# A change to a kernel

A Trainium2 kernel in raw Bass. Each change is traced through the code before it is run; then its result is given, and at the end why.

## The inputs

From the reference program:

~~~python
kernel_name = 'mk_adaln_attn_ffn_d1_seqx_r8_b8c92d'
~~~

The reference program's inputs, by name, type and shape:

~~~text
x: float32 [128, 32, 512]
cond_128: float32 [128, 128]
fside_S_0: float32 [32]
L0_cond_W0: float32 [128, 128]
L0_cond_b0: float32 [128]
L0_cond_W1: float32 [128, 128]
L0_cond_b1: float32 [128]
L0_cond_W2: float32 [128, 8]
L0_cond_b2: float32 [8]
L0_cond_weight: float32 [8, 32, 32, 1]
L0_cond_bias_k: float32 [8, 32]
L0_attn_in_proj_w: float32 [10304, 512]
L0_attn_conv_weight: float32 [6144, 4]
L0_attn_conv_bias: float32 [6144]
L0_attn_dt_bias: float32 [64]
L0_attn_A_log: float32 [64]
L0_attn_D: float32 [64]
L0_attn_norm_weight: float32 [4096]
L0_attn_out_proj_w: float32 [512, 4096]
L0_cond2_weight: float32 [32, 8, 9]
L0_cond2_c_weight: float32 [32, 128]
L0_ffn_qweight: int32 [8, 512, 16]
L0_ffn_lut4: float32 [512, 16]
L0_ffn_lut8: float32 [512, 256]
L0_ffn_bias: float32 [512]
~~~

## The kernel

This version passes the check below. Parts that the changes do not touch are left out, as marked.

~~~python
from contextlib import ExitStack
import concourse.bass as bass
from concourse import mybir
F32 = mybir.dt.float32
F32R = mybir.dt.float32r
I32 = mybir.dt.int32
U8 = mybir.dt.uint8
ALU = mybir.AluOpType
ACT = mybir.ActivationFunctionType
AX = mybir.AxisListType
ds = bass.ds
P = 128
NB, L, DM = 128, 32, 512
TOK = NB * L
BLK = 512
NBLK = TOK // BLK
TT = BLK // P
BT = P // L
KC = DM // P
H, HP, NS, G = 64, 64, 128, 8
INNER = H * HP
GN = G * NS
CONV = INNER + 2 * GN
HG = H // G
GI = INNER // G
CT = GI // P
# ... lines 27 to 31 left out
NIT = G * NBLK
# ... lines 33 to 35 left out
R = 4
NQ = (KW - 1 + R - 1) // R + 1
# ... lines 38 to 40 left out
NCBQ = KW * R
# ... lines 42 to 45 left out
NCV = 2 + CT
NPJ_ALL = NCV + CT
NWC = NCV + CT + KC
SEGB = TT * HG * L // 512
# ... lines 50 to 66 left out
class Places:
    def __init__(self, nc, at, end):
        self.nc, self.at, self.end = nc, at, end
    def take(self, name, shape, dt=F32):
        self.at = (self.at + 31) // 32 * 32
        t = self.nc.alloc_sbuf_tensor_at(name, shape, dt, offset=self.at)
# ... lines 73 to 79 left out
        self.at = (self.at + 31) // 32 * 32
# ... lines 81 to 88 left out
def weight_rows(a, n, g):
    if n >= NPJ_ALL:
        return a["L0_attn_out_proj_w"].rearrange("(m r) i -> r m i", r=R)[n - NPJ_ALL, :, ds(g * GI, GI)]
    first = ([2 * INNER + g * NS, 2 * INNER + GN + g * NS] + [INNER + g * GI + c * P for c in range(CT)]
             + [g * GI + c * P for c in range(CT)])
    return a["L0_attn_in_proj_w"][ds(first[n], P), :]
def mix_part(nc, a, sh, ctx):
    def sem(name):
        return ctx.enter_context(nc.semaphore(name))
    sb = Places(nc, sh.stage_at, sh.wot_at).take
# ... lines 99 to 124 left out
    ht = [Places(nc, sh.gy_at, sh.gy_at + HT_BYTES).take("ht_out", [P, 2, KC, BLK], F32R), sh.ht]
    over_segr = Places(nc, sh.segr_at, sh.segr_at + 4 * 2 * TT * HG * L)
    leaf = [over_segr.take(f"leaf4_{n}", [P, DM]) for n in range(3)]
    sp_e = over_segr.take("sp_e", [P, 2 * TT * H])
    raw = [nc.alloc_sbuf_tensor_at(f"raw{n}", [P, DM], F32, offset=TOP + 4 * DM * (2 * n + 1)) for n in range(NPJ_ALL)]
# ... lines 130 to 142 left out
    p_mlp, p_wdt = sh.bank[4:6]
    p_h = sh.bank[2:4] + sh.bank[0:2]
    p_agg = sh.bank[0:2]
    p_dt = sh.bank[6:8]
# ... lines 147 to 151 left out
    s_exp = sem("s1_experts_loaded")
# ... lines 153 to 185 left out
    sh.s_mixed = s_lo
    sh.s_turned = s_wps
# ... lines 188 to 193 left out
    def high_of(n):
        if n < NPJ_ALL:
            return sh.wt[:, n, 0, :, :].rearrange("p k c -> p (k c)"), sh.bank[TURN[n]][:, :]
        k = n - NPJ_ALL
        return sh.wot[:, 0, :, k * P:(k + 1) * P], sh.bank[TURN[n]][:, :].rearrange("p (c d) -> p c d", c=CT)
# ... lines 199 to 203 left out
    def copy_block(copy, c, lo, hi):
        rows = slice(c * L, (c + 1) * L)
# ... lines 206 to 209 left out
    def act_copy(act):
        return lambda dst, src: act.activation(dst, src, ACT.Copy)
    def by_position(plane):
        return plane.rearrange("p t (w s k) -> p t w k s", s=8, k=4)
    def sync_part(sp):
# ... lines 215 to 221 left out
        def load_x(j, u):
            sp.dma_start(xb[u][:, :, :], x_blk[ds(j, 1)].rearrange("o p t d -> p (o t) d")).then_inc(s_x[u], 16)
        for n in range(5):
            sp.dma_start(raw_chunk(n), weight_rows(a, n, 0)).then_inc(s_rawin[n], 16)
        for u in range(2):
            sp.sem_inc(s_hst[u], 16)
# ... lines 228 to 236 left out
        for s in range(R):
# ... lines 238 to 297 left out
    def tensor_part(pe):
        def turn(n):
# ... lines 300 to 305 left out
            for k in range(KC):
                ins = pe.transpose(sh.bank[TURN[n]][:, k * P:(k + 1) * P], raw_chunk(n)[:, k * P:(k + 1) * P], sh.ident[:, :])
# ... lines 308 to 335 left out
        pe.wait_ge(s_exp, 32)
# ... lines 337 to 446 left out
    def scalar_part(act):
        act.dma_start(cw[:, :], a["L0_cond2_c_weight"]).then_inc(s_cond, 16)
        act.dma_start(b2[:, :], a["L0_cond_b2"].partition_broadcast(NB)).then_inc(s_net[2], 16)
        act.dma_start(bias_k[:, :], a["L0_cond_bias_k"]).then_inc(s_exp, 16)
        act.dma_start(experts[:, :], a["L0_cond_weight"].rearrange("k o i u -> k (o i u)")).then_inc(s_exp, 16)
# ... lines 452 to 454 left out
        def weight_high(n):
            act.wait_ge(s_wps, n + 1)
            dst, src = high_of(n)
            act.activation(dst, src, ACT.Copy).then_inc(s_whi, 1)
# ... lines 459 to 478 left out
        act.activation(sh.mask_gtr[:, :], sh.mask_gt[:, :], ACT.Copy).then_inc(s_neg, 1)
# ... lines 480 to 496 left out
        def high(j, k):
# ... lines 498 to 500 left out
            act.activation(ht[j % 2][:, 0, k, :], p_h[k][:, :], ACT.Copy).then_inc(s_hi, 1)
        def low_plane(b):
            act.activation(sh.low_bits[:, b, :, :].rearrange("p t (w k s) -> p t w k s", s=8, k=4), by_position(bits[:, b, :, :]),
                           ACT.Copy).then_inc(s_plane, 1)
        for jj in range(NBLK // 2):
# ... lines 506 to 519 left out
            else:
                act.wait_ge(s_pe, 9)
                act.activation(wdt_t[:, 0, :, :].rearrange("p k h -> p (k h)"), p_wdt[:, 0:KC * H], ACT.Copy).then_inc(s_act, 1)
# ... lines 523 to 526 left out
                act.activation(sh.mask0[:, :, :].rearrange("p t (w k s) -> p t w k s", s=8, k=4), by_position(bits[:, 0, :, :]), ACT.Copy,
# ... lines 528 to 542 left out
            if jj == 2:
                act.wait_ge(s_bits, 4)
                act.activation(sh.hi[:, :, :].rearrange("p t (w k s) -> p t w k s", s=8, k=4), by_position(bits[:, 4, :, :]),
                               ACT.Copy).then_inc(s_plane, 1)
# ... lines 547 to 560 left out
    def vector_part(dve):
# ... lines 562 to 569 left out
        def make_lut_differences(lut):
            pair = lut[:, :, :].rearrange("p t (c u) -> p t c u", u=2).bitcast(I32)
            dve.tensor_tensor(pair[:, :, :, 1], pair[:, :, :, 1], pair[:, :, :, 0], ALU.bitwise_xor).then_inc(s_lutx, 1)
# ... lines 573 to 585 left out
        dve.sem_inc(s_lo, KC)
# ... lines 587 to 596 left out
        dve.tensor_scalar(att[:, :], att[:, :], erec[:, :], None, ALU.mult).then_inc(s_dve, 1)
# ... lines 598 to 629 left out
        dve.tensor_reduce(sh.mask_le[:, :], sh.mask_cb[:, :].rearrange("p (c l) -> p l c", l=L), axis=AX.X,
# ... lines 631 to 657 left out
        def decode(jj):
            def pair(n, dst, done=0):
                if NW4 * jj + done:
                    dve.wait_ge(s_w4, NW4 * jj + done)
                dve.tensor_scalar(dst.bitcast(I32), sh.mask0[:, jj, :], lut4[:, jj, 2 * n + 1:2 * n + 2].bitcast(I32),
                                  lut4[:, jj, 2 * n:2 * n + 1].bitcast(I32), ALU.bitwise_and, ALU.bitwise_xor).then_inc(s_w4, 1)
            def join(b, dst, src, done):
                if jj == 0:
                    dve.wait_ge(s_plane, b + 1)
                dve.wait_ge(s_w4, NW4 * jj + done)
                dve.copy_predicated(dst, sh.low_bits[:, b, jj, :], src).then_inc(s_w4, 1)
# ... lines 669 to 673 left out
            la, (lb, lc, ld) = w4[:, jj, :], [x[:, :] for x in leaf]
            pair(0, la)
            pair(1, lb)
# ... lines 677 to 680 left out
            pair(2, lc)
# ... lines 682 to 685 left out
            join(1, la, lb, 2)
            pair(3, ld)
            next_low(1)
            pair(4, lb, 4)
            join(1, lc, ld, 5)
            pair(5, ld, 7)
            next_low(2)
            join(2, la, lc, 7)
# ... lines 694 to 697 left out
            pair(6, lc, 9)
            join(1, lb, ld, 8)
            if jj < OT - 1:
                next_low(3)
            pair(7, ld, 11)
# ... lines 703 to 705 left out
            join(1, lc, ld, 12)
            if jj == 2:
                dve.wait_ge(s_neg, 3)
                dve.tensor_scalar(sh.neg_a[:, :], sh.neg_a[:, :], -1.0, None, ALU.mult).then_inc(s_neg, 1)
            join(2, lb, lc, 13)
            if jj < OT - 1:
                next_low(5)
            join(3, la, lb, 14)
# ... lines 714 to 725 left out
def attend_part(nc, a, sh, ctx):
    def sem(name):
        return ctx.enter_context(nc.semaphore(name))
    place = Places(nc, next_place(nc), RAW_AT)
    sb = place.take
    sh.stage_at = place.at
    stage = [sb(f"stage{n}", [P, DM]) for n in range(NSTAGE)]
    wt, ht, acc = sh.wt, sh.ht, sh.acc
    sh.wot_at = place.at
    wot = sb("wot", [P, 2, CT, DM], F32R)
    sh.wnext_at = place.at
    wnext = sb("wnext", [P, 2, 2, DM], F32R)
    cvw = sb("cvw", [P, NCV, TAPS])
    cvb = sb("cvb", [P, NCV])
    dsk = sb("dsk", [P, CT])
    nw = sb("nw", [P, CT])
    xc, z, y = sh.xc, sh.z, sh.y
    adt = sb("adt", [P, TT, HG])
    adts = sb("adts", [P, 2, TT * HG], F32R)
    rv = sb("rv", [P, TT])
    r = sb("r", [P, TT])
    here = sb("here", [P, DM], U8)
    warm = sb("warm", [P, 1])
    ssum = sb("ssum", [P, TT])
    gy_at = sh.gy_at = place.skip_to_line_of(sh.wot_at)
    gy = sb("gy", [P, CT, 2, BLK], F32R)
    sh.segr_at = place.skip_to_line_of(sh.mask_gtr_at)
# ... lines 753 to 763 stand in the diff
    bank = sh.bank
    XT, SEG, CB, OUT, SSQ, NEXT = (4, 5, 6, 7), (4, 5), 3, (5, 6, 7, 4), 3, (5, 6)
    scanned = sh.low_banks
    s_raw = [sem(f"s2_raw{u}") for u in range(2)]
    s_nps = sem("s2_nps")
    s_nhi = sem("s2_nhi")
    s_nlo = sem("s2_nlo")
    s_nst = sem("s2_nst")
    s_wt = [sem(f"s2_wt{n}") for n in range(NCV + CT)]
    s_wot = sem("s2_wot")
    sh.s_wt, sh.s_wot = s_wt, s_wot
    s_cvp = sem("s2_conv_params")
    s_dnp = sem("s2_d_norm_params")
    s_ht = sem("s2_ht")
    s_accin = sem("s2_accin")
    s_xin = [sem(f"s2_xin{t}") for t in range(TT)]
    s_xsort = sem("s2_x_sorted")
    s_accst = sh.s_accst
    s_proj = sem("s2_proj")
    s_tap = sem("s2_tap")
    s_cvstep = sem("s2_cvstep")
    s_conv = sem("s2_conv")
    s_silu = sem("s2_silu")
    s_z = sem("s2_z")
    s_adt = sem("s2_adt")
    s_segr = sem("s2_segr")
    s_seg = sem("s2_seg")
    s_exp = sem("s2_exp")
    s_xt = sem("s2_xt")
# ... lines 793 to 799 stand in the diff
    s_uhi = sem("s2_uhi")
    s_ulo = sem("s2_ulo")
    s_sq = sem("s2_sq")
    s_sqsum = sem("s2_sqsum")
    s_sqturn = sem("s2_squares_turned")
    s_ssq = sem("s2_ssq")
    s_rv = sem("s2_rv")
    s_r = sem("s2_r")
    s_out = sem("s2_out")
    s_acc = sem("s2_acc")
    s_w8 = sem("s2_w8")
    s_w8go = sem("s2_w8_operands_ready")
    NCP, NDP = 6, 3
    NPJ = NCV + CT
    cw = a["L0_attn_conv_weight"]
    cb = a["L0_attn_conv_bias"].rearrange("(c o) -> c o", o=1)
    d_v = a["L0_attn_D"].rearrange("(g c u) -> u g c", g=G, u=2)
    nw_v = a["L0_attn_norm_weight"].rearrange("(g c p) -> g p c", g=G, p=P)
    def load_conv_params(g, queue):
        for lo, n, c0 in ((0, 1, INNER + g * NS), (1, 1, INNER + GN + g * NS), (2, CT, g * GI)):
            queue.dma_start(cvw[:, lo:lo + n, :], cw[ds(c0, n * P), :].rearrange("(c p) k -> p c k", p=P)).then_inc(s_cvp, 16)
            queue.dma_start(cvb[:, lo:lo + n], cb[ds(c0, n * P), :].rearrange("(c p) o -> p (c o)", p=P)).then_inc(s_cvp, 16)
    def first_params(sp):
        sp.sem_inc(s_accst, 16)
        sp.sem_inc(s_ht, 16)
        load_conv_params(0, sp)
        load_d_norm(0, sp)
    sh.first_params = first_params
    def load_d_norm(g, queue):
        for u in range(2):
            queue.dma_start(dsk[u * HP:(u + 1) * HP, :], d_v[u, ds(g, 1), :].to_broadcast([HP, CT])).then_inc(s_dnp, 16)
        queue.dma_start(nw[:, :], nw_v[ds(g, 1)].rearrange("o p c -> p (o c)")).then_inc(s_dnp, 16)
    def sync_part(sp):
# ... lines 833 to 841 left out
        def step(g, j, last, first=False):
# ... lines 843 to 853 left out
            if turn:
                for n in range(NPJ - 1):
                    sp.wait_ge(s_proj, NPJ * it + n + 1)
                    sp.dma_start(wt[:, n, :, :, :].rearrange("p a k n -> p (a k n)").bitcast(F32),
                                 sh.wt_d[ds(g, 1), n].rearrange("o p n -> p (o n)")).then_inc(s_wt[n], 16)
                    if n == NCV:
                        sp.wait_ge(s_conv, NCV * (it + 1))
                        load_conv_params(nxt, sp)
            if over:
                sp.wait_ge(s_proj, NPJ * it + 7)
                sp.dma_start(sh.w4_nat[:, :, :].rearrange("p t i -> p (t i)"), sh.w4_d).then_inc(sh.s_w, 16)
                x2p_v = sh.acc_d.rearrange("(j b i) (s m) -> j s i b m", b=BLK // L, i=L, s=R)
                for h in range(2):
                    bs = slice(h * BLK // L // 2, (h + 1) * BLK // L // 2)
                    for s in range(R):
                        sp.dma_start(sh.x2p0[s * L:(s + 1) * L, bs, 1:1 + P], x2p_v[0, s, :, bs, :]).then_inc(sh.s_x2p[0][h], 16)
                sp.dma_start(sh.x2_0[:, :, :, :].rearrange("p t r m -> p t (r m)"), acc_v[0]).then_inc(sh.s_x2[0], 16)
            if not last:
                sp.wait_ge(s_nlo, 2 * it + 2)
                for u, n in enumerate(next_chunks(j)):
                    sp.dma_start(sh.wt_d[ds(g, 1), n].rearrange("o p n -> p (o n)"),
# ... lines 875 to 880 left out
                    sp.wait_ge(s_ulo, CT * it + t + 1)
                    sp.dma_start(z[:, t, :], x_v[j, :, t, :]).then_inc(s_xin[t], 16)
            if over:
                sp.dma_start(sh.ctx_all[:, :], sh.ctxb_d.rearrange("b o -> (b o)").partition_broadcast(P)).then_inc(sh.s_par, 16)
                sp.dma_start(sh.bias[:, :], a["L0_ffn_bias"].partition_broadcast(P)).then_inc(sh.s_par, 16)
            if turn:
                n = NPJ - 1
                sp.wait_ge(s_nst, 32 * it + 64)
                sp.dma_start(wt[:, n, :, :, :].rearrange("p a k n -> p (a k n)").bitcast(F32),
                             sh.wt_d[ds(g, 1), n].rearrange("o p n -> p (o n)")).then_inc(s_wt[n], 16)
                sp.wait_ge(s_u, CT * (it + 1))
                load_d_norm(nxt, sp)
                sp.wait_ge(s_out, TT * (it + 1))
                for k in range(KC):
                    sp.dma_start(wot[:, :, :, k * P:(k + 1) * P].rearrange("p a c n -> p (a c) n").bitcast(F32),
                                 sh.wt_d[ds(g, 1), NPJ + k].rearrange("o p (a n) -> p (o a) n", n=P)).then_inc(s_wot, 16)
            sp.wait_ge(s_acc, TT * it + 2 * TT)
            sp.dma_start(acc_v[j], acc[:, :, :]).then_inc(s_accst, 16)
        sp.sem_inc(s_nst, 32)
        sp.wait_ge(sh.s_turned, NWC)
        for j in range(NBLK):
            step(0, j, False, first=True)
        with sp.Fori(1, G - 1) as g:
            for j in range(NBLK):
                step(g, j, False)
        for j in range(NBLK):
# ... lines 907 to 922 stand in the diff
        v = sh.gmask[:, :].rearrange("p (q o) -> p q o", o=CG)
        for n, (base, step, cm) in enumerate(((0, -CG, 1), (CG - 1, CG, -1))):
            pool.wait_ge(sh.s_mask, n + 2)
            pool.affine_select(out=v, in_=v, compare_op=ALU.is_ge, fill=0.0, base=base,
# ... lines 927 to 936 stand in the diff
            for q in range(NQ):
                for r_out in range(R):
                    k = R * q + s - r_out
                    if 0 <= k < KW:
                        pool.tensor_tensor(sh.cbq[rows, q, r_out, :].rearrange("p (g o) -> p g o", o=CG),
                                           sh.cbn[rows, :, k].unsqueeze(1).to_broadcast([L, L // CG, CG]), same,
# ... lines 943 to 953 stand in the diff
        root(NIT - 1)
    def tensor_part(pe):
        def attend(g, j, prepare):
            it = NBLK * g + j
            def project(n):
                pe.wait_ge(s_wt[n], 16 * g + 16)
                pb = bank[PROJ_BANK[n]]
                for q, (l, rr) in enumerate(PASSES):
                    for k in range(KC):
                        ins = pe.matmul(pb[:, :], wt[:, n, l, k, :], ht[:, rr, k, :],
                                        start=(q == 0 and k == 0), stop=(q == 2 and k == KC - 1))
                ins.then_inc(s_proj, 1)
            def turn_x(t):
                for c in range(CT):
                    ins = pe.transpose(bank[XT[t]][:, c * P:(c + 1) * P], xc[:, 2 + c, t * P:(t + 1) * P], sh.ident[:, :])
                ins.then_inc(s_xt, 1)
            def scan(c):
                for t in range(TT):
                    for u in range(2):
                        h = 2 * c + u
                        for b in range(BT):
                            rows = slice(b * L, (b + 1) * L)
                            ins = pe.matmul(scanned[u * HP:(u + 1) * HP, b, (c * TT + t) * L:(c * TT + t + 1) * L],
                                            dtx[rows, t, h * HP:(h + 1) * HP], m[rows, t, h, :], start=True, stop=True)
                return ins
            pe.wait_ge(s_ht, 16 * it + 16)
            for n in range(NCV):
                if n == 0:
                    pe.wait_ge(s_y, CT * it + CT)
                elif n >= 3:
                    pe.wait_ge(s_conv, NCV * it + n - 2)
                project(n)
            pe.wait_ge(s_wot, 16 * KC * g + 16 * KC)
            pe.wait_ge(s_silu, NCV * it + 2)
            pe.wait_ge(s_rv, it + 1)
            for t in range(TT):
                for b in range(BT):
                    cols = slice(t * P + b * L, t * P + (b + 1) * L)
                    ins = pe.matmul(bank[CB][b * L:(b + 1) * L, t * L:(t + 1) * L], xc[:, 0, cols], xc[:, 1, cols],
                                    start=True, stop=True)
            ins.then_inc(s_cb, 1)
            pe.wait_ge(s_segr, 2 * it + 4)
            pe.wait_ge(s_acc, TT * it + TT)
            for q in range(SEGB):
                for half in range(2):
                    ins = pe.matmul(bank[SEG[q]][:, :], sh.mask_gtr[:, :],
                                    segr[:, half, q * 2 * HG:(q + 1) * 2 * HG, :].rearrange("p h l -> p (h l)"),
                                    start=(half == 0), stop=(half == 1))
                ins.then_inc(s_seg, 1)
            for c in range(CT - 2):
                pe.wait_ge(s_conv, NCV * it + 4 + c)
                project(NCV + c)
            pe.wait_ge(s_silu, NCV * it + NCV)
            pe.wait_ge(s_exp, SEGB * it + SEGB)
            for t in range(TT):
                turn_x(t)
            pe.wait_ge(s_conv, NCV * it + NCV)
            project(NCV + CT - 2)
            for u in range(2 if prepare else 0):
                pe.wait_ge(s_raw[u], 16 * it + 16)
                pe.wait_ge(s_dtx, TT * it + 2 + u)
# ... lines 1015 to 1021 stand in the diff
                ins = scan(c)
            ins.then_inc(s_yp, 1)
            project(NCV + CT - 1)
            if prepare:
                pe.wait_ge(s_nlo, 2 * it + 2)
            for c in range(CT):
                if c == CT - 1:
                    pe.wait_ge(s_y, CT * it + 2 * CT)
                    pe.wait_ge(s_sqsum, (CT - 1) * (it + 1))
                    for t in range(TT):
                        ins = pe.transpose(bank[SSQ][:, t * P:(t + 1) * P], y[:, 0, t * P:(t + 1) * P], sh.ident[:, :])
                    ins.then_inc(s_sqturn, 1)
                pe.wait_ge(s_ulo, CT * it + c + 1)
                for t in range(TT):
                    if c == 0 and OUT[t] == PROJ_BANK[NCV + CT - 1]:
                        pe.wait_ge(s_z, CT * it + 2 * CT)
                    for q, (l, rr) in enumerate(PASSES):
                        ins = pe.matmul(bank[OUT[t]][:, :], gy[:, c, l, t * P:(t + 1) * P], wot[:, rr, c, :],
                                        start=(c == 0 and q == 0), stop=(c == CT - 1 and q == 2))
                    if c == CT - 1:
                        ins.then_inc(s_out, 1)
        with pe.Fori(0, G - 1) as g:
            with pe.Fori(0, NBLK) as j:
                attend(g, j, True)
        with pe.Fori(0, NBLK) as j:
            attend(G - 1, j, False)
        pe.wait_ge(s_y, CT * NIT + CT)
        pe.wait_ge(sh.s_cbq, NCBQ)
        pe.wait_ge(sh.s_halo, 2)
        pe.wait_ge(sh.s_x2p[0][0], 16 * R)
        for t in range(2):
            conv2(pe, bank[t], sh.x2p0, sh.cbq, t).then_inc(sh.s_cv, 1)
    def scalar_part(act):
        def attend(g, j, prepare, first=False):
            it = NBLK * g + j
            def silu(n):
                act.wait_ge(s_conv, NCV * it + n + 1)
                act.activation(xc[:, n, :], xc[:, n, :], ACT.Silu).then_inc(s_silu, 1)
            def gate(c):
                act.wait_ge(s_proj, NPJ * it + NCV + c + 1)
                act.activation(z[:, c, :], bank[PROJ_BANK[NCV + c]][:, :], ACT.Silu).then_inc(s_z, 1)
            def skip(c):
                act.activation(xc[:, 2 + c, :], xc[:, 2 + c, :], ACT.Copy, scale=dsk[:, c:c + 1]).then_inc(s_skip, 1)
            def high(c):
                act.wait_ge(s_u, CT * it + c + 1)
                act.activation(gy[:, c, 0, :], z[:, c, :], ACT.Copy).then_inc(s_uhi, 1)
                act.activation(y[:, c, :], y[:, c, :], ACT.Square).then_inc(s_sq, 1)
            act.activation(warm[:, :], sh.ones[:, 0:1], ACT.Silu)
            for n in range(NCV):
                act.wait_ge(s_proj, NPJ * it + n + 1)
                if n == 0:
                    act.wait_ge(s_cvp, 16 * NCP * g + 16 * NCP)
                act.activation(xc[:, n, :], bank[PROJ_BANK[n]][:, :], ACT.Identity, bias=cvb[:, n:n + 1],
                               scale=cvw[:, n, TAPS - 1:TAPS]).then_inc(s_tap, 1)
                if 0 < n < NCV - 1:
                    silu(n - 1)
            for q in range(SEGB):
                act.wait_ge(s_seg, SEGB * it + SEGB + q + 1)
                act.activation(decay[:, 2 * q:2 * q + 2, :, :].rearrange("p t h l -> p (t h l)"),
                               bank[SEG[q]][:, :], ACT.Exp).then_inc(s_exp, 1)
            silu(NCV - 2)
# ... lines 1083 to 1090 stand in the diff
            for u in range(2 if prepare else 0):
                act.wait_ge(s_nps, 2 * it + u + 1)
                act.wait_ge(s_nst, 32 * it + 32)
                act.activation(wnext[:, u, 0, :], bank[NEXT[u]][:, :], ACT.Copy).then_inc(s_nhi, 1)
            skip(2)
            skip(3)
            high(0)
            high(1)
            gate(3)
            high(2)
            high(3)
            act.wait_ge(s_sqturn, it + 1)
            act.wait_ge(s_rv, it + 1)
            for t in range(TT):
                ins = act.activation(bank[SSQ][:, t * P:(t + 1) * P], bank[SSQ][:, t * P:(t + 1) * P], ACT.Copy, accum_out=ssum[:, t:t + 1])
            ins.then_inc(s_ssq, 1)
            if first:
                act.wait_ge(s_accst, 16 * it + 16)
                for t in range(TT):
                    act.wait_ge(s_xin[t], 16 * it + 16)
                    act.activation(acc[:, t, :].rearrange("p (r m) -> p r m", r=R), z[:, t, :].rearrange("p (m r) -> p r m", r=R),
                                   ACT.Copy).then_inc(s_xsort, 1)
        with act.Fori(0, NBLK) as j:
            attend(0, j, True, first=True)
        with act.Fori(1, G - 1) as g:
            with act.Fori(0, NBLK) as j:
                attend(g, j, True)
        with act.Fori(0, NBLK) as j:
            attend(G - 1, j, False)
    def vector_part(dve):
        lut8 = sh.lut8[:, :, :].rearrange("p t c -> p (t c)").bitcast(I32)
        la, lb, lc, ld = (x[:, :] for x in leaf)
        def attend(wt_tile, gl, j, prepare, first=False):
            g = G // OT * wt_tile + gl
            it = NBLK * g + j
            def w8_step(done):
                dve.wait_ge(s_w8, NW8 * it + done + 1)
            def pair(n, dst, done):
                w8_step(done)
                dve.tensor_scalar(dst.bitcast(I32), sh.mask0[:, wt_tile, :], lut8[:, ds(NLOW * it + 2 * n + 1, 1)],
                                  lut8[:, ds(NLOW * it + 2 * n, 1)], ALU.bitwise_and, ALU.bitwise_xor).then_inc(s_w8, 1)
            def join(b, dst, src, done=None):
                if done is not None:
                    w8_step(done)
                    dve.sem_inc(s_w8go, 1)
                dve.copy_predicated(dst, sh.low_bits[:, b, wt_tile, :], src).then_inc(s_w8, 1)
            def find_here(done):
                w8_step(done)
                dve.tensor_scalar(here[:, :], sh.hi[:, wt_tile, :], sh.code_no[:, ds(NBLK * gl + j, 1)], None,
                                  ALU.is_equal).then_inc(s_w8, 1)
            dve.wait_ge(s_segr, 2 * it + 2)
            dve.tensor_tensor(adt[:, :, :], sh.dt[:, ds(TT * j, TT), ds(HG * g, HG)],
                              sh.neg_a[:, ds(HG * g, HG)].unsqueeze(1).to_broadcast([P, TT, HG]), ALU.mult).then_inc(s_adt, 1)
            dve.wait_ge(s_adt, 4 * it + 1)
            dve.tensor_scalar(adt[:, :, :], adt[:, :, :], DECAY_FLOOR, None, ALU.max).then_inc(s_adt, 1)
            dve.wait_ge(s_adt, 4 * it + 2)
            adt_v = adt[:, :, :].rearrange("p t h -> p (t h)")
# ... lines 1148 to 1160 stand in the diff
                    dst = xc[:, n, :].rearrange("p (b l) -> p b l", l=L)[:, :, k:L]
                    ins = dve.scalar_tensor_tensor(dst, src, cvw[:, n, TAPS - 1 - k:TAPS - k], dst, ALU.mult, ALU.add)
                    if k < TAPS - 1:
                        ins.then_inc(s_cvstep, 1)
                        dve.wait_ge(s_cvstep, (TAPS - 2) * (NCV * it + n) + k)
                ins.then_inc(s_conv, 1)
                if n == 2:
                    pair(0, la, 0)
                elif n == 3:
                    pair(1, lb, 0)
                elif n == 4:
                    pair(2, lc, 0)
                elif n == 5:
                    pair(3, ld, 0)
# ... lines 1175 to 1200 stand in the diff
                                  ALU.subtract).then_inc(s_nlo, 1)
            def low(c):
                dve.wait_ge(s_uhi, CT * it + c + 1)
                dve.tensor_tensor(gy[:, c, 1, :], z[:, c, :], gy[:, c, 0, :].bitcast(F32), ALU.subtract).then_inc(s_ulo, 1)
            def by_residue(plane):
                return plane.rearrange("p (t b l) -> p b t l", t=TT, l=L)
            for c in range(CT):
                if c == 0:
                    dve.wait_ge(s_yp, it + 1)
                    dve.wait_ge(s_dnp, 16 * NDP * g + 16 * NDP)
                dve.wait_ge(s_skip, CT * it + c + 1)
                dve.tensor_tensor(by_residue(y[:, c, :]), by_residue(xc[:, 2 + c, :]),
                                  scanned[:, :, c * P:(c + 1) * P].rearrange("p b (t l) -> p b t l", l=L),
                                  ALU.add).then_inc(s_y, 1)
                dve.wait_ge(s_z, CT * it + CT + c + 1)
                dve.wait_ge(s_y, CT * it + CT + c + 1)
                dve.scalar_tensor_tensor(z[:, c, :], z[:, c, :], nw[:, c:c + 1], y[:, c, :], ALU.mult, ALU.mult).then_inc(s_u, 1)
                if c > 0:
                    low(c - 1)
            def add_squares(c):
                dve.wait_ge(s_sq, CT * it + c + 1)
                if c > 1:
                    dve.wait_ge(s_sqsum, (CT - 1) * it + c - 1)
# ... lines 1224 to 1242 stand in the diff
            for t in range(TT):
                dve.wait_ge(s_out, TT * it + t + 1)
                if first:
                    dve.wait_ge(s_xsort, TT * it + t + 1)
                dve.scalar_tensor_tensor(acc[:, t, :], bank[OUT[t]][:, :], r[:, t:t + 1], acc[:, t, :],
                                         ALU.mult, ALU.add).then_inc(s_acc, 1)
        with dve.Fori(0, NBLK) as j:
            attend(0, 0, j, True, first=True)
        with dve.Fori(0, NBLK) as j:
            attend(0, 1, j, True)
        for wt_tile in range(1, OT):
            with dve.Fori(0, G // OT - (wt_tile == OT - 1)) as gl:
                with dve.Fori(0, NBLK) as j:
                    attend(wt_tile, gl, j, True)
        with dve.Fori(0, NBLK) as j:
            attend(OT - 1, G // OT - 1, j, False)
    def open_gpsimd(pool):
        pool.sem_inc(s_segr, 2)
    def open_tensor(pe):
        pe.sem_inc(s_seg, SEGB)
    def open_scalar(act):
        act.sem_inc(s_z, CT)
    def open_vector(dve):
# ... lines 1266 to 1271 stand in the diff
def mix_and_attend(nc, a, sh):
    with ExitStack() as ctx:
        sh.bank = [sh.low_banks[:, n, :] for n in range(BT)] + [ctx.enter_context(nc.psum_tensor(f"bank{n}", [P, 512], F32)) for n in range(BT, 8)]
        opens, attends = attend_part(nc, a, sh, ctx)
        open_gpsimd, open_tensor, open_scalar, open_vector = opens
        attend_sync, attend_gpsimd, attend_tensor, attend_scalar, attend_vector = attends
        mix_sync, mix_gpsimd, mix_tensor, mix_scalar, mix_vector = mix_part(nc, a, sh, ctx)
        with nc.Block() as block:
            @block.sync
            def _(sp):
                mix_sync(sp)
                attend_sync(sp)
            @block.gpsimd
            def _(pool):
                open_gpsimd(pool)
                mix_gpsimd(pool)
                attend_gpsimd(pool)
            @block.tensor
            def _(pe):
                open_tensor(pe)
                mix_tensor(pe)
                attend_tensor(pe)
            @block.scalar
            def _(act):
                open_scalar(act)
                mix_scalar(act)
# ... lines 1298 to 1309 left out
def stage3(nc, a, sh, out):
    with ExitStack() as ctx:
        def sb(name, shape, dt=F32):
            return ctx.enter_context(nc.sbuf_tensor(name, shape, dt))
        def sem(name):
            return ctx.enter_context(nc.semaphore(name))
        w4, ctxb, bias, cbq = sh.w4_nat, sh.ctx_all, sh.bias, sh.cbq
        wq_at = next_place(nc)
        wq = sb("wq", [P, 2, 2, R, DM], F32R)
        x2 = [sh.x2_0, sb("x2_1", [P, TT, R, P])]
        x2p = [sh.x2p0, sb("x2p1", [P, BLK // L, MW])]
        xb = sb("x2b", [P, TT, DM])
        x3 = [sb(f"x3_{u}", [P, R, P]) for u in range(2)]
        sq = [sb(f"sq{u}", [P, R, P]) for u in range(2)]
# ... lines 1324 to 1327 left out
        x3t = sb("x3t", [P, 2, TT, R, P], F32R)
# ... lines 1329 to 1359 left out
        with nc.Block() as block:
            x2_v = sh.acc_d.rearrange("(j t p) d -> j p t d", t=TT, p=P)
            x2p_v = sh.acc_d.rearrange("(j b i) (s m) -> j s i b m", b=BLK // L, i=L, s=R)
            out_v = out.rearrange("b i d -> (b i) d").rearrange("(j t p) d -> j t p d", t=TT, p=P)
            @block.sync
            def _(sp):
                def load_rows(jj, u):
                    sp.dma_start(x2[u][:, :, :, :].rearrange("p t r m -> p t (r m)"),
                                 x2_v[ds(2 * jj + u, 1)].rearrange("o p t d -> p (o t) d")).then_inc(s_x2[u], 16)
                def load_phases(jj, u, halves=(0, 1)):
                    for h in halves:
                        bs = slice(h * BLK // L // 2, (h + 1) * BLK // L // 2)
                        for s in range(R):
                            sp.dma_start(x2p[u][s * L:(s + 1) * L, bs, 1:1 + P],
                                         x2p_v[ds(2 * jj + u, 1), s, :, bs, :].rearrange("o i b m -> i (o b) m")).then_inc(s_x2p[u][h], 16)
                def store(jj, u, t):
                    sp.wait_ge(s_fin, no(jj, u, t) + 1 + TT)
                    sp.dma_start(out_v[ds(2 * jj + u, 1), t].rearrange("o p d -> p (o d)"), res[u][:, t, :]).then_inc(s_out[u], 16)
                for u in range(2):
                    sp.sem_inc(s_out[u], 16 * TT)
                load_phases(0, 1)
                load_rows(0, 1)
                sp.wait_ge(sh.s_accst, 16 * NIT + 16)
                with sp.Fori(0, NJJ - 1) as jj:
# ... lines 1384 to 1397 left out
            def _(pool):
# ... lines 1399 to 1404 left out
                def with_bias(jj, u, t):
# ... lines 1406 to 1408 left out
                    pool.tensor_tensor(xb[:, t, :].rearrange("p (m r) -> p m r", r=R), x2[u][:, t, :, :].rearrange("p r m -> p m r"),
                                       bias[:, :].rearrange("p (m r) -> p m r", r=R), ALU.add).then_inc(s_xb, 1)
# ... lines 1411 to 1413 left out
                with pool.Fori(0, NJJ - 1) as jj:
# ... lines 1415 to 1422 left out
            def _(pe):
                pe.sem_inc(s_y, TT)
                n = 0
                pe.wait_ge(s_w, 16)
                for w in (w4, sh.w8):
                    for r in range(R):
                        if READ_OUT[n]:
                            pe.wait_ge(s_wlo, READ_OUT[n])
                        for t in range(OT):
                            ins = pe.transpose(p_tr[n][:, t * P:(t + 1) * P], w[:, t, :].rearrange("p (m r) -> p r m", r=R)[:, r, :],
# ... lines 1433 to 1435 left out
                def conv(jj, u, t):
                    if t % 2 == 0:
                        pe.wait_ge(s_x2p[u][t // 2], 16 * R * jj + 16 * R)
# ... lines 1439 to 1444 left out
                def ffn(jj, u, t):
                    pe.wait_ge(s_x3lo, no(jj, u, t) + 3)
                    pe.wait_ge(s_fin, no(jj, u, t) + 3)
                    for q in range(2):
                        pe.wait_ge(s_wlo, R * q + R)
                        for n, (l, rr) in enumerate(PASSES):
                            for r in range(R):
                                ins = pe.matmul(p_y[t % 2][q][:, :], x3t[:, l, t, r, :], wq[:, q, rr, r, :],
                                                start=(n == 0 and r == 0), stop=(n == 2 and r == R - 1))
                        ins.then_inc(s_ycold if q == 0 else s_y, 1)
                pe.wait_ge(s_halo, 4)
                with pe.Fori(0, NJJ - 1) as jj:
# ... lines 1457 to 1466 left out
            def _(act):
                def weights_high(q):
                    for r in range(R):
                        act.wait_ge(s_wps, R * q + r + 1)
                        act.activation(wq[:, q, 0, r, :], p_tr[R * q + r][:, :], ACT.Copy).then_inc(s_whi, 1)
                def tile(j, t):
                    act.wait_ge(s_x3, TT * j + t + 3)
                    act.wait_ge(s_y, TT * j + t + 1)
                    act.activation(x3t[:, 0, t, :, :], x3[t % 2][:, :, :], ACT.Copy).then_inc(s_x3hi, 1)
# ... lines 1476 to 1480 left out
                with act.Fori(0, NBLK - 1) as j:
# ... lines 1482 to 1487 left out
            def _(dve):
                dve.sem_inc(s_x3, 2)
                dve.sem_inc(s_x3lo, 2)
                dve.sem_inc(s_sqs, 2)
                dve.sem_inc(s_hot, 4)
                dve.sem_inc(s_fin, TT)
                def weights_low(q):
                    for r in range(R):
                        dve.wait_ge(s_whi, R * q + r + 1)
                        dve.tensor_tensor(wq[:, q, 1, r, :], p_tr[R * q + r][:, :], wq[:, q, 0, r, :].bitcast(F32), ALU.subtract).then_inc(s_wlo, 1)
                dve.wait_ge(s_par, 32)
                def context(jj, u, t):
                    dve.wait_ge(s_cv, no(jj, u, t) + 1)
                    dve.wait_ge(s_x3lo, no(jj, u, t) + 1)
                    dve.tensor_tensor(x3[t % 2][:, :, :].rearrange("p r (b o) -> p r b o", o=L),
                                      p_cv[t % 2][:, :].rearrange("p (b r o) -> p r b o", r=R, o=L),
                                      ctxb[:, ds(no(jj, u, t) * P, P)].rearrange("p (b o) -> p b o", o=L).unsqueeze(1).to_broadcast([P, R, BT, L]),
# ... lines 1505 to 1514 left out
                def finish(jj, u, t):
# ... lines 1516 to 1520 left out
                    dve.scalar_tensor_tensor(res[u][:, t, :], p_y[t % 2][0][:, :], cold[:, t:t + 1], xb[:, t, :],
                                             ALU.mult, ALU.add).then_inc(s_half, 1)
                    dve.wait_ge(s_half, no(jj, u, t) + 1)
                    dve.wait_ge(s_y, no(jj, u, t) + 1 + TT)
                    dve.scalar_tensor_tensor(res[u][:, t, :], p_y[t % 2][1][:, :], hot[:, t:t + 1], res[u][:, t, :],
                                             ALU.mult, ALU.add).then_inc(s_fin, 1)
# ... lines 1527 to 1532 left out
                with dve.Fori(0, NJJ - 1) as jj:
# ... lines 1534 to 1544 left out
def build(nc, a, out):
    sh = Shared()
    with ExitStack() as ctx:
        def sb(name, shape, dt=F32):
            return ctx.enter_context(nc.sbuf_tensor(name, shape, dt))
        ctx.enter_context(nc.allow_non_contiguous_dma(reason="parameters laid out by channel, a few KB"))
        sh.ident = sb("ident", [P, P])
        sh.ones = sb("ones", [P, P])
        sh.w8 = sb("w8", [P, OT, DM])
        sh.cbn = sb("cbn", [P, CG, KW])
        sh.cbq = sb("cbq", [P, NQ, R, L])
        sh.gmask = sb("gmask", [P, P])
        def sem(name):
            return ctx.enter_context(nc.semaphore(name))
        sh.s_accst = sem("residual_stored")
        sh.s_cbn = sem("conv2_weights_loaded")
        sh.s_mask = sem("conv2_mask")
        sh.s_cbq = sem("conv2_weights_spread")
        sh.s_halo = sem("halo_zeroed")
        sh.s_w = sem("w4_loaded")
        sh.s_par = sem("ctx_bias_loaded")
        sh.s_x2 = [sem(f"rows_loaded{u}") for u in range(2)]
        sh.s_x2p = [[sem(f"phases_loaded{u}{h}") for h in range(2)] for u in range(2)]
        sh.s_cv = sem("conv2_done")
        sh.low_banks = ctx.enter_context(nc.psum_tensor("low_banks", [P, BT, 512], F32))
        sh.p_cv = [sh.low_banks[:, u, :] for u in range(2)]
        def at_top(name, shape, offset, dt=F32):
            return nc.alloc_sbuf_tensor_at(name, shape, dt, offset=TOP + offset)
        sh.mix = nc.alloc_sbuf_tensor_at("mix", [P, NBLK * TT, P], F32, offset=RAW_AT)
        sh.xb = [nc.alloc_sbuf_tensor_at(f"xb{u}", [P, TT, DM], F32, offset=RAW_AT + 4 * TOK + 4 * TT * DM * u) for u in range(2)]
        sh.xc = nc.alloc_sbuf_tensor_at("xc", [P, NCV, BLK], F32, offset=RAW_AT)
        sh.z = nc.alloc_sbuf_tensor_at("z", [P, CT, BLK], F32, offset=RAW_AT + 4 * NCV * BLK)
        sh.y = nc.alloc_sbuf_tensor_at("y", [P, CT, BLK], F32, offset=RAW_AT + 4 * (NCV + CT) * BLK)
        sh.leaf8 = [nc.alloc_sbuf_tensor_at(f"leaf8_{n}", [P, DM], F32, offset=RAW_AT + 4 * (NCV + 2 * CT) * BLK + 4 * DM * n) for n in range(2)]
        sh.wt = at_top("wt", [P, NCV + CT, 2, KC, P], 0, F32R)
        sh.ht = at_top("ht", [P, 2, KC, BLK], WT_BYTES, F32R)
        sh.acc = at_top("acc", [P, TT, DM], WT_BYTES + HT_BYTES)
        sh.w4_nat = at_top("w4_nat", [P, OT, DM], W4_AT)
        sh.x2p0 = at_top("x2p0", [P, BLK // L, MW], X2P_AT)
        sh.x2_0 = at_top("x2_0", [P, TT, R, P], X2_AT)
        sh.ctx_all = at_top("ctx_all", [P, TOK], CTX_AT)
        sh.bias = at_top("bias", [P, DM], BIAS_AT)
        attn = ctx.enter_context(ExitStack())
        def sb2(name, shape, dt=F32):
            return attn.enter_context(nc.sbuf_tensor(name, shape, dt))
        sh.mask_cb = sb2("mask_cb", [P, P])
        sh.mask_gt = sb2("mask_gt", [P, P])
        sh.mask_gtr_at = next_place(nc)
        sh.mask_gtr = sb2("mask_gtr", [P, P], F32R)
        sh.mask_le = sb2("mask_le", [P, L])
        sh.neg_half = sb2("neg_half", [P, TT])
        sh.code_no = sb2("code_no", [P, NLOW])
        sh.dt = sb2("dt_all", [P, TOK // P, H])
        sh.neg_a = sb2("neg_a", [P, H])
        sh.mask0 = sb2("mask0", [P, OT, DM], I32)
        sh.low_bits = sb2("low_bits", [P, 4, OT, DM], U8)
        sh.hi = sb2("hi_code", [P, OT, DM], U8)
        sh.lut8 = sb2("lut8", [P, OT, NCODE])
        sh.h_d = nc.dram_tensor("h_d", (NBLK, P, 2 * KC * BLK), F32).ap()
        sh.acc_d = nc.dram_tensor("acc_d", (TOK, DM), F32).ap()
        sh.aggb_d = nc.dram_tensor("aggb_d", (2, NB, L), F32).ap()
        sh.ctxb_d = nc.dram_tensor("ctxb_d", (NB, L), F32).ap()
        sh.wt_d = nc.dram_tensor("wt_d", (G, NWC, P, 2 * KC * P), F32).ap()
        sh.w4_d = nc.dram_tensor("w4_d", (P, OT * DM), F32).ap()
# ... lines 1609 to 1629 left out
~~~

## The check

Each version is built for the chip and then run in the instruction-level simulator with its race detector on. The run must end, and the outputs must be finite and agree with the reference within bounds. A version can fail by a data race, a semaphore race, a deadlock, NaN or inf, wrong values, a read of memory that it has not written, or a refusal by the build. The simulator fills memory that was never written with NaN and refuses most reads of bytes that still belong to an earlier tile.

## Change 1, to the kernel above

~~~diff
--- before.py
+++ after.py
@@ -753,11 +753,11 @@
     segr = sb("segr", [P, 2, TT * HG, L], F32R)
     decay = y[:, CT // 2:, :].rearrange("p c n -> p (c n)").rearrange("p (t h l) -> p t h l", t=TT, h=HG)
     sh.cbm_at = place.at
-    cbm = sb("cbm", [P, TT, L])
-    sb("qw_room", [P, TT, P - L])
+    sb("qw_room", [P, TT, P])
     sh.dtx_at = place.at
     dtx = sb("dtx", [P, TT, GI])
     m = nc.alloc_sbuf_tensor_at("m", [P, TT, HG, L], F32, offset=gy_at)
+    step_of = nc.alloc_sbuf_tensor_at("step_of", [P, TT, HG, L], F32, offset=gy_at + 4 * TT * HG * L)
     leaf = stage[2:] + sh.leaf8
     sh.stage, sh.wot = stage, wot
     sh.acc_at = TOP + WT_BYTES + HT_BYTES
@@ -793,7 +793,10 @@
     s_dtx = sem("s2_dtx")
     s_skip = sem("s2_x_times_d")
     s_cb = sem("s2_cb")
-    s_cbm = sem("s2_cbm")
+    s_stepgo = sem("s2_step_place_free")
+    s_step = sem("s2_dt_spread")
+    s_stepped = sem("s2_decay_times_dt")
+    s_m = sem("s2_scan_matrix")
     s_yp = sem("s2_yp")
     s_y = sem("s2_y")
     s_u = sem("s2_u")
@@ -907,16 +910,28 @@
             step(G - 1, j, True)
         sp.wait_ge(s_nst, 32 * NBLK * (G - 1) + 32)
     def gpsimd_part(pool):
-        def scan_products(it):
+        def scan_products(g, j):
+            it = NBLK * g + j
             for half in range(2):
                 pool.wait_ge(s_adt, 4 * it + 3 + half)
                 pool.wait_ge(s_seg, SEGB * it + SEGB)
                 pool.tensor_tensor(segr[:, half, :, :], adts[:, half, :].bitcast(F32).unsqueeze(2).to_broadcast([P, TT * HG, L]),
                                    sh.mask_le[:, :].unsqueeze(1).to_broadcast([P, TT * HG, L]), ALU.mult).then_inc(s_segr, 1)
+            pool.wait_ge(s_m, SEGB * it + SEGB)
+            pool.sem_inc(s_stepgo, 1)
+            pool.tensor_tensor(step_of[:, :, :, :], sh.dt[:, ds(TT * j, TT), ds(HG * g, HG)].unsqueeze(3).to_broadcast([P, TT, HG, L]),
+                               sh.mask_le[:, :].unsqueeze(1).unsqueeze(1).to_broadcast([P, TT, HG, L]), ALU.mult).then_inc(s_step, 1)
+        def decay_products(g, j):
+            it = NBLK * g + j
+            pool.wait_ge(s_step, it + 1)
+            for q in range(SEGB):
+                tiles = slice(q * TT // SEGB, (q + 1) * TT // SEGB)
+                pool.wait_ge(s_exp, SEGB * it + q + 1)
+                pool.tensor_tensor(decay[:, tiles, :, :], decay[:, tiles, :, :], step_of[:, tiles, :, :], ALU.mult).then_inc(s_stepped, 1)
         def root(it):
             pool.wait_ge(s_rv, it + 2)
             pool.tensor_tensor(r[:, :], rv[:, :], sh.neg_half[:, 0:TT], ALU.pow).then_inc(s_r, 1)
-        scan_products(0)
+        scan_products(0, 0)
         pool.wait_ge(s_segr, 4)
         pool.memset(sh.cbq[:, :, :, :], 0.0).then_inc(sh.s_mask, 1)
         pool.memset(sh.gmask[:, :], 1.0).then_inc(sh.s_mask, 1)
@@ -927,10 +942,11 @@
                                pattern=[[step, P // CG], [0, CG]], channel_multiplier=cm).then_inc(sh.s_mask, 1)
         pool.wait_ge(sh.s_cbn, 16 * R * (L // CG))
         pool.wait_ge(sh.s_mask, 4)
+        decay_products(0, 0)
         root(0)
         spread = 0
         for s in range(R):
-            scan_products(1 + s)
+            scan_products(0, 1 + s)
             pool.wait_ge(s_segr, 2 * s + 6)
             rows = slice(s * L, (s + 1) * L)
             same = sh.gmask[rows, rows].rearrange("p (g o) -> p g o", o=CG)
@@ -943,11 +959,21 @@
                                            ALU.mult).then_inc(sh.s_cbq, 1)
                         spread += 1
             pool.wait_ge(sh.s_cbq, spread)
+            decay_products(0, 1 + s)
             root(1 + s)
-        with pool.Fori(1 + R, NIT - 1) as it:
-            scan_products(it)
-            root(it)
-        scan_products(NIT - 1)
+        def scan_pass(g, j):
+            scan_products(g, j)
+            decay_products(g, j)
+            root(NBLK * g + j)
+        with pool.Fori(1 + R, NBLK) as j:
+            scan_pass(0, j)
+        with pool.Fori(1, G - 1) as g:
+            with pool.Fori(0, NBLK) as j:
+                scan_pass(g, j)
+        with pool.Fori(0, NBLK - 1) as j:
+            scan_pass(G - 1, j)
+        scan_products(G - 1, NBLK - 1)
+        decay_products(G - 1, NBLK - 1)
         pool.wait_ge(s_proj, NPJ * (NIT - 1) + 7)
         pool.memset(sh.x2p0[:, :, 0:1], 0.0).then_inc(sh.s_halo, 1)
         pool.memset(sh.x2p0[:, :, 1 + P:], 0.0).then_inc(sh.s_halo, 1)
@@ -1015,7 +1041,7 @@
                 for k in range(KC):
                     ins = pe.transpose(bank[NEXT[u]][:, k * P:(k + 1) * P], stage[u][:, k * P:(k + 1) * P], sh.ident[:, :])
                 ins.then_inc(s_nps, 1)
-            pe.wait_ge(s_cbm, it + 1)
+            pe.wait_ge(s_m, SEGB * it + 2 * SEGB)
             pe.wait_ge(s_dtx, TT * it + TT)
             pe.wait_ge(s_z, CT * it + CT + 3)
             for c in range(CT):
@@ -1083,8 +1109,10 @@
             silu(NCV - 1)
             gate(0)
             gate(1)
+            for t in range(TT):
+                act.wait_ge(s_xt, TT * it + t + 1)
+                act.activation(dtx[:, t, :], bank[XT[t]][:, :], ACT.Copy).then_inc(s_dtx, 1)
             act.wait_ge(s_dnp, 16 * NDP * g + 16 * NDP)
-            act.wait_ge(s_xt, TT * it + TT)
             skip(0)
             skip(1)
             gate(2)
@@ -1148,13 +1176,7 @@
             dve.tensor_copy(adts[:, 0, :], adt_v).then_inc(s_adt, 1)
             dve.wait_ge(s_adt, 4 * it + 3)
             dve.tensor_tensor(adts[:, 1, :], adt_v, adts[:, 0, :].bitcast(F32), ALU.subtract).then_inc(s_adt, 1)
-            def spread_cb():
-                dve.wait_ge(s_cb, it + 1)
-                dve.tensor_tensor(cbm[:, :, :], bank[CB][:, 0:TT * L].rearrange("p (t l) -> p t l", t=TT),
-                                  sh.mask_le[:, :].unsqueeze(1).to_broadcast([P, TT, L]), ALU.mult).then_inc(s_cbm, 1)
             for n in range(NCV):
-                if n == NCV - 1:
-                    spread_cb()
                 dve.wait_ge(s_tap, NCV * it + n + 1)
                 for k in range(1, TAPS):
                     src = bank[PROJ_BANK[n]][:, :].rearrange("p (b l) -> p b l", l=L)[:, :, 0:L - k]
@@ -1175,26 +1197,28 @@
                     find_here(0)
             def scan_matrix(q):
                 tiles = slice(q * TT // SEGB, (q + 1) * TT // SEGB)
-                dve.wait_ge(s_exp, SEGB * it + q + 1)
-                dve.tensor_tensor(m[:, tiles, :, :], cbm[:, tiles, :].unsqueeze(2).to_broadcast([P, TT // SEGB, HG, L]),
-                                  decay[:, tiles, :, :], ALU.mult)
-            def times_dt(t):
-                dve.wait_ge(s_xt, TT * it + t + 1)
-                dve.tensor_tensor(dtx[:, t, :].rearrange("p (h c) -> p h c", h=HG),
-                                  bank[XT[t]][:, :].rearrange("p (h c) -> p h c", h=HG),
-                                  sh.dt[:, ds(TT * j + t, 1), ds(HG * g, HG)].rearrange("p o h -> p (o h)").unsqueeze(2).to_broadcast([P, HG, HP]),
-                                  ALU.mult).then_inc(s_dtx, 1)
-            dve.wait_ge(s_cbm, it + 1)
+                if q == 0:
+                    dve.wait_ge(s_cb, it + 1)
+                dve.wait_ge(s_stepped, SEGB * it + q + 1)
+                products = bank[CB][:, 0:TT * L].rearrange("p (t l) -> p t l", t=TT)
+                dve.tensor_tensor(m[:, tiles, :, :], products[:, tiles, :].unsqueeze(2).to_broadcast([P, TT // SEGB, HG, L]),
+                                  decay[:, tiles, :, :], ALU.mult).then_inc(s_m, 1)
             for q in range(SEGB):
                 scan_matrix(q)
             join(1, la, lb, 5)
             join(1, lc, ld)
-            for t in range(TT):
-                times_dt(t)
             pair(4, lb, 6)
             pair(5, ld, 7)
             join(2, la, lc)
             join(1, lb, ld, 9)
+            pair(6, lc, 10)
+            pair(7, ld, 11)
+            join(1, lc, ld, 13)
+            join(2, lb, lc, 14)
+            join(3, la, lb, 15)
+            w8_step(16)
+            dve.sem_inc(s_w8go, 1)
+            dve.copy_predicated(sh.w8[:, wt_tile, :], here[:, :], la).then_inc(s_w8, 1)
             for u in range(2 if prepare else 0):
                 dve.wait_ge(s_nhi, 2 * it + u + 1)
                 dve.tensor_tensor(wnext[:, u, 1, :], bank[NEXT[u]][:, :], wnext[:, u, 0, :].bitcast(F32),
@@ -1224,19 +1248,10 @@
                 dve.tensor_tensor(y[:, 0, :], y[:, 0, :], y[:, c, :], ALU.add).then_inc(s_sqsum, 1)
             add_squares(1)
             low(CT - 1)
-            pair(6, lc, 10)
             add_squares(2)
-            pair(7, ld, 11)
             add_squares(3)
             dve.wait_ge(s_ssq, it + 1)
-            w8_step(13)
             dve.tensor_scalar(rv[:, :], ssum[:, :], 1.0 / GI, EPS, ALU.mult, ALU.add).then_inc(s_rv, 1)
-            join(1, lc, ld)
-            join(2, lb, lc, 14)
-            join(3, la, lb, 15)
-            w8_step(16)
-            dve.sem_inc(s_w8go, 1)
-            dve.copy_predicated(sh.w8[:, wt_tile, :], here[:, :], la).then_inc(s_w8, 1)
             dve.wait_ge(s_r, it + 1)
             if not first:
                 dve.wait_ge(s_accin, 16 * (it - NBLK) + 16)
@@ -1266,6 +1281,7 @@
         dve.sem_inc(s_y, CT)
         dve.sem_inc(s_acc, TT)
         dve.sem_inc(s_rv, 1)
+        dve.sem_inc(s_m, SEGB)
         dve.sem_inc(s_w8, 1)
     return ((open_gpsimd, open_tensor, open_scalar, open_vector),
             (sync_part, gpsimd_part, tensor_part, scalar_part, vector_part))
~~~

### Trace

1. Hunks in order.
- 753: `cbm` goes, `qw_room` grows to [P, TT, P]; new `step_of` [P, TT, HG, L] at `gy_at + 4*TT*HG*L`.
- 793: `s_cbm` replaced by `s_stepgo`, `s_step`, `s_stepped`, `s_m`.
- 907: `scan_products(g, j)` writes `step_of` after a wait on `s_m`; new `decay_products` multiplies `decay` in place.
- 927, 943: calls added; Pool loops split by g and j.
- 1015: PE waits `s_m` in place of `s_cbm`.
- 1083: ACT copies `bank[XT[t]]` to `dtx`, increments `s_dtx`; the `s_xt >= TT*it+TT` wait is replaced by waits per t.
- 1148: `spread_cb` removed.
- 1175: `scan_matrix` reads `bank[CB]` directly, waits `s_cb`, `s_stepped`, increments `s_m`; `times_dt` removed; w8 tail moved up.
- 1224: old w8 tail removed.
- 1266: `s_m` opened with SEGB.

2. Sizes. TT=4, HG=8, L=32, CT=4, NCV=6, NPJ=10, SEGB=2, NIT=64. `cbm` plus old `qw_room` was 4·32+4·96 = 4·128 floats; unchanged, so `dtx_at` stays. `gy` [P, 4, 2, 512] is 16384 bytes: `gy[:, c, l, :]` at (2c+l)·2048. `m` covers 0..4096 = `gy[:, 0]`. `step_of` covers 4096..8192 = `gy[:, 1, 0]` and `gy[:, 1, 1]`. In bounds, but a new alias.

3. Counts of `s_m`. It opens at 2 and gains 2 per pass: after pass it, 2it+4. Pool in pass it waits `s_m >= 2it+2`: pass 0 needs 2, met by the opening; pass 1 needs 4, the two `scan_matrix` of pass 0; pass 63 needs 128, those of pass 62. PE waits 2it+4, the current pass, which matches. `s_step` reaches it+1, `s_stepped` 2it+q+1, both as waited. `s_dtx` still gains 4 per pass, now from ACT. The arithmetic is consistent.

4. Who else uses `gy[:, 1]` in pass it-1? ACT `high(1)` writes `gy[:, 1, 0, :]`, DVE `low(1)` writes `gy[:, 1, 1, :]` and increments `s_ulo`, and PE reads both in the OUT matmuls `gy[:, c, l, ...]` at c=1. The completion signal for those matmuls is `s_out`, attached only at c == CT-1.

5. Question: is Pool's write of `step_of` in pass it ordered after those PE reads of pass it-1? Pool's waits before the write:
- `root(it-1)`: `s_rv >= it+1`, that is the `rv` instruction of pass it-1. It follows `s_ssq`, which follows `s_sqturn`, incremented by the SSQ transposes at c == 3. Those transposes stand in the PE stream after the OUT matmuls for c = 0, 1, 2.
- `s_adt >= 4*it+3+half`: DVE increments of pass it. On DVE, pass it begins after the closing loop of pass it-1, where `dve.wait_ge(s_out, TT*it+t+1)` is taken for t = 0..3. So the `adts` copy in pass it is issued after all `s_out` of pass it-1, i.e. after the last matmul of group t=3 completes. The Trainium skill, "TensorE: Matmul & The Clock Gate", states that matmuls start and end in program order, so the c=1 reads are finished by then.
The write after read is closed by `pool.wait_ge(s_adt, 4*it+3+half)`. The writes by `high(1)` and `low(1)` precede those matmuls through `s_ulo`.

6. Reverse direction: `high(1)` of pass it overwrites `step_of` after Pool reads it? `high(1)` waits `s_u`, DVE waits `s_yp`, PE scan waits `s_m >= 2it+4`, and `scan_matrix(q)` waited `s_stepped`. Chain complete. Pool's own read of `step_of` waits `s_step >= it+1`; its rewrite in the next pass is behind `s_m`, which follows `s_stepped`.

7. Pass 0 and the mix part. `ht[0]` ("ht_out") is placed at `sh.gy_at` with shape [P, 2, KC, BLK], 16384 bytes, over all of `gy`. In the mix part ACT `high(j, k)` writes `ht[j % 2]`, and `s_hst` semaphores indicate a DMA store of it. Pool runs `scan_products(0, 0)` straight after `mix_gpsimd`. Its waits: `s_adt >= 3, 4`, `s_seg >= 2` (opened), `s_m >= 2` (opened). `s_adt` comes from DVE's attend, after DVE's whole mix part. That orders DVE's low-plane writes of ht, and through them ACT's highs. It does not by itself order the DMA that reads `ht[0]` for block 6, the last even block. Previously the first write into this range was `m`, much later, behind `s_exp` and PE's `s_ht`; now it is `step_of` at bytes 4096..8192, `ht[0][:, 0, 2:4, :]`, issued at the very start of pass 0. The waits on `s_hst` are in lines left out. The same Pool function already writes `segr`, over `leaf` and `sp_e`, which are engine-used tiles and are covered by `s_adt`; a store from SBUF by DMA is not covered by an engine's progress unless DVE waits on `s_hst`. DVE writing `ht[0]` for block j waits for the store of block j-2 at most; the store of block 6 has no later writer in the mix part to wait for it. The printed waits of the new write contain nothing tied to `s_hst`.

8. Bank CB=3 read moved later. DVE reads `bank[3]` in `scan_matrix` after `s_cb`. Writers after: `turn_x` uses 4..7. `project(NCV + c)` writes `PROJ_BANK[6]`, `[7]` after `s_conv >= 6it+4+c`, and `project(8)` after `s_conv >= 6it+6`. Before, `spread_cb` ran ahead of conv n=5, so `project(8)` was ordered after it; now `scan_matrix` runs after conv 5 and `project(8)` is not behind `s_m`. `PROJ_BANK` is left out, so whether bank 3 is hit cannot be shown. The scan writes all low banks 0..3 and waits `s_m`, which covers it. One PSUM input per instruction: legal.

9. ACT copies from XT banks. `project(8)` and NEXT transposes: NEXT (5, 6) waits `s_dtx >= 4it+2+u`, copies t=1, 2 of banks 5, 6. Matches. `skip` follows the wait on `s_xt` at 4it+4. `dtx` rewrite against the previous scan: `s_xt` follows the earlier scan in PE order.

10. `decay` aliases `y[:, 2:]`. Pool waits `s_exp`; DVE's y writes follow `s_yp`. SBUF operands only, legal for Pool. Values: m = CB·decay·dt·mask with dt on the partition token, the same token as the `dtx` rows, so the product is unchanged.

11. Deadlock. Pool: `decay_products(it)` needs `s_exp`, which needs `s_seg`, `s_segr`, already issued. `root` follows. In pass 0 it waits `s_cbn` first, loaded independently. In pass 63 the halo wait on `s_proj` 7 is met. The w8 tail: counts keep their sequence, `join(1, lc, ld, 13)` carries the wait formerly in `w8_step(13)`; the extra `s_w8go` increment has no printed waiter. No cycle appears.

12. Weighing. Steady-state aliases close. Two places stay open on the printed lines: the early `step_of` write over `ht_out` with only opened semaphores and `s_adt` before it (step 7), and the later read of bank 3 (step 8). Step 7 is met first, and its printed waits give no order against the store of block 6. The forecast is a data race, with a pass possible if omitted waits cover it.

Verdict before the run: it fails with a data race (chance of passing: 45 in 100).

### Result

The version failed with a data race.

~~~text
RaceCondition: Serialization hazard (Pool instruction with Q7 core 2 reading SBUF partitions 32-47 then Pool instruction with Q7 core 0 reading SBUF partitions 32-47): the earlier instruction is Pool instruction #57 and engine Pool is only synchronized with Pool instructions through #56 when the current instruction issues; two Q7 cores both reading, or both writing, the same 16 SBUF partitions at the same time can corrupt data and hang the Pool engine (seen on trn2 hardware). Make the Pool engine wait for the earlier instruction's completion before it issues the current one.
Earlier instruction:
I-1019 :  PL TensorTensor out=[dt.float32@step_of_87_set:[[1024, 128], [1, 1024]]] in=[dt.float32@dt_all_set+512:[[2048, 128], [64, 4], [1, 8], [0, 32]], dt.float32@mask_le_set:[[32, 128], [0, 4], [0, 8], [1, 32]]] op=AluOpType.mult  update:S[s2_dt_spread]++1
Current instruction:
I-1021 :  PL TensorTensor wait:S[s2_segr]>=8 out=[dt.float32@cbq_set+12288:[[384, 32], [1, 32]]] in=[dt.float32@cbn_set+2305:[[72, 32], [0, 4], [9, 8]], dt.float32@gmask_set+4128:[[128, 32], [1, 32]]] op=AluOpType.mult  update:S[conv2_weights_spread]++1
~~~

## Trying a fix

The message names two Pool reads of partitions 32-47. I-1019, instruction #57, is the `step_of` product over 128 partitions, so core 2 serves them. I-1021 is a `cbq` product whose operands start at partition 32, so core 0 serves them. Its wait `s2_segr>=8` is `2 * s + 6` with s = 1: two opened increments plus two for each of passes 0, 1 and 2. Those end at #56. The change appended the `step_of` product to `scan_products`, after the last `s_segr` increment, so the old wait no longer covers everything the call issues. `s_step` is awaited only in `decay_products`, after the spread. The repair has to supply a wait for pass 1+s, whose increment brings `s_step` to s + 2, before the first row-sliced product. The same line serves s = 2 and s = 3; the pass 0 memsets start at partition 0 and keep the core mapping.

~~~diff
--- before.py
+++ after.py
@@ -949,4 +949,5 @@
             scan_products(0, 1 + s)
             pool.wait_ge(s_segr, 2 * s + 6)
+            pool.wait_ge(s_step, s + 2)
             rows = slice(s * L, (s + 1) * L)
             same = sh.gmask[rows, rows].rearrange("p (g o) -> p g o", o=CG)
~~~

Each pass adds one to `s_step`, so s + 2 is reached exactly by the `step_of` product of pass 1+s. That product is already issued and needs nothing from the spread, so the wait adds no cycle. The row-sliced products then start after #57 and its counterparts. The later handover to `decay_products` keeps its `s_cbq` wait. The remaining risk is a fault hidden in the looped passes or the last one; the aliases traced there appear closed, so a pass is likely. Chance of passing: 81 in 100.

The patched version passed the check.

The run confirms that the added wait on `s_step` removes the reported fault and that no other fault stops the check; the patched version was not run on a chip. The patch cures the fault. It gives up the overlap of the `step_of` product with the start of the `cbq` spread, also at s = 0, where both instructions start at partition 0 and the core mapping agrees. All of the change is kept.

## Why change 1 failed

Two Q7 cores may not both read, or both write, the same 16 partitions at once; the message states this rule. The Trainium skill, "GPSIMD Engine Reference", agrees that consecutive Pool instructions are no barrier between cores. Before the change, `pool.wait_ge(s_segr, 2 * s + 6)` covered the last instruction of `scan_products`, and so everything the call had issued. The message says the hazard was seen on trn2.

The trace in hindsight. The data race was forecast from a wrong cause. Step 7 decided it, suspecting `step_of` against a store of `ht_out`, and rested on left-out `s_hst` waits. Step 8 rested on the left-out `PROJ_BANK`. The patched version keeps both the early `step_of` write and the late `bank[CB]` read, so neither trips the check; on a chip, not run.

Step 12 is false in "Two places stay open": a third was printed, the `step_of` product followed by the 32-row `cbq` spread behind `pool.wait_ge(s_segr, 2 * s + 6)` alone. No step examined that Pool neighbour. The sizes and counts in steps 2 and 3 recompute correctly.

To carry over. When an instruction is appended to a Pool helper, check each caller's waits: a wait or an explicit drain must cover the new last instruction before a Pool instruction that, by starting at a different partition, has another core read the same 16 partitions that the new one reads, write those that it writes, or read the bytes that it writes.
